# A change to a kernel

A Trainium2 kernel in raw Bass. Each change is traced through the code before it is run; then its result is given, and at the end why.

## The inputs

From the reference program:

~~~python
kernel_name = 'mk_seq_postln_d2_jaxref_r8_7d7fcf'
~~~

The reference program's inputs, by name, type and shape:

~~~text
L0_attn_x: float32 [8, 256, 128]
L0_attn_Wq: float32 [128, 128]
L0_attn_bq: float32 [128]
L0_attn_Wk: float32 [128, 128]
L0_attn_bk: float32 [128]
L0_attn_Wv: float32 [128, 128]
L0_attn_bv: float32 [128]
L0_attn_Wo: float32 [128, 128]
L0_attn_bo: float32 [128]
L0_ffn_Ws: float32 [128, 8]
L0_ffn_bs: float32 [8]
L0_ffn_W1: float32 [8, 128, 512]
L0_ffn_b1: float32 [8, 512]
L0_ffn_W2: float32 [8, 512, 128]
L0_ffn_b2: float32 [8, 128]
L1_attn_Wq: float32 [128, 128]
L1_attn_bq: float32 [128]
L1_attn_Wl: float32 [128, 32]
L1_attn_bl: float32 [32]
L1_attn_Wk: float32 [32, 128]
L1_attn_bk: float32 [128]
L1_attn_Wv: float32 [32, 128]
L1_attn_bv: float32 [128]
L1_attn_Wo: float32 [128, 128]
L1_attn_bo: float32 [128]
L1_ffn_keys: float32 [16, 128]
L1_ffn_w1: float32 [16, 512, 128]
L1_ffn_b1: float32 [16, 512]
L1_ffn_w2: float32 [16, 128, 512]
L1_ffn_b2: float32 [16, 128]
L1_ffn_rw: float32 [16, 128]
L1_ffn_rb: float32 [16]
~~~

## The kernel

This version passes the check below. Parts that the changes do not touch are left out, as marked.

~~~python
from contextlib import ExitStack
import numpy as np
import concourse.bass as bass
from concourse import mybir
F32 = mybir.dt.float32
F16 = mybir.dt.float16
BF16 = mybir.dt.bfloat16
I32 = mybir.dt.int32
ALU = mybir.AluOpType
ACT = mybir.ActivationFunctionType
AX = mybir.AxisListType
P = 128
TOK = 2048
# ... lines 14 to 22 left out
SCALE = float(np.float32(1.0) / np.sqrt(np.float32(HD)))
EPS = 1e-5
E0, E1 = 8, 16
F = 512
NF = F // P
CAP = TOK // E0
TOPK = 4
LAT = 32
CH = 512
NROWS = [E0 * NT, E1 * NT]
KT = [n // P for n in NROWS]
NJT = [E0 * CAP // P, TOK * TOPK // P + E1]
DUMMY = TOK
# ... lines 36 to 42 stand in the diff
            12: [12], 13: [13], 14: [14], 15: [15]}.get(u, [])
def soft_units_alone(u):
    return soft_units(2) + soft_units(3) if u == 1 else soft_units(u + 2) if u > 1 else []
def program(nc, d):
    ctx = ExitStack()
    with ctx:
        def sb(name, shape, dt=F32):
            return ctx.enter_context(nc.sbuf_tensor(name, shape, dt))
        def sem(name):
            return ctx.enter_context(nc.semaphore(name))
        ident = sb("ident", [P, P])
# ... lines 54 to 57 left out
        bits = sb("bits", [P, NBITS // 2 * 4], I32)
# ... lines 59 to 82 left out
        XT = sb("XT", [P, TOK])
# ... lines 84 to 92 left out
        rt1 = sb("rt1", [P, 2, 2 * P])
# ... lines 94 to 115 left out
        eqb = sb("eqb", [P, NT, E0], BF16)
# ... lines 117 to 119 left out
        cnt = sb("cnt", [P, E0], BF16)
# ... lines 121 to 128 left out
        thr = sb("thr", [P, 1])
        thr_wide = sb("thr_wide", [P, P])
        cand = sb("cand", [P, 4])
        need = sb("need", [P, E0])
# ... lines 133 to 144 stand in the diff
        slice_of = [Y[:, :, :], XB[:, :, :]] + [Wflat[:, TOK * i:TOK * (i + 1)].rearrange("p (t c) -> p t c", c=P)
                                                for i in range(2)]
        triX = sb("triX", [P, P + 1], BF16)
        triC = sb("triC", [P, P + 1], BF16)
        same_e = sb("same_e", [P, P], BF16)
        before = sb("before", [P, P], BF16)
# ... lines 151 to 154 left out
        dtok = sb("dtok", [P, 2])
        dexp = sb("dexp", [P, 2, P], F16)
        slot_in = sb("slot_in", [P, P], F16)
        tile_at = sb("tile_at", [P, NJT[1]])
        slot_at = sb("slot_at", [P, NJT[1]])
        pcol = sb("pcol", [P, 4])
        selz = sb("selz", [P, 1 + E1 * NT], BF16)
        nrow = sb("nrow", [P, 2], BF16)
        padi = sb("padi", [P, 2], I32)
        padf = sb("padf", [P, 2])
        padb = sb("padb", [P, 2], BF16)
        lo = sb("lo", [P, 2])
        padp = sb("padp", [P, 2])
# ... lines 168 to 184 stand in the diff
        consts_in = sem("consts_in")
        weights_in = sem("weights_in")
        first_in = sem("first_in")
        x_in = sem("x_in")
# ... lines 189 to 252 left out
        w_in = sem("w_in")
# ... lines 254 to 256 left out
        ne_done = sem("ne_done")
        pad_ready = sem("pad_ready")
        lo_done = sem("lo_done")
        indj_ready = sem("indj_ready")
        ej_done = sem("ej_done")
        ej_ready = sem("ej_ready")
        scratch_in = sem("scratch_in")
        xs_in = [sem("xs_in0"), sem("xs_in1")]
        even_back = sem("even_back")
        odd_back = [sem(f"odd_back{i}") for i in range(4)]
        ind_ready = sem("ind_ready")
# ... lines 268 to 274 stand in the diff
        slice_back = [sem(f"slice_back{i}") for i in range(4)]
        pair_ready = sem("pair_ready")
        slot_open = sem("slot_open")
        tp_done = sem("tp_done")
        xsT_ready = sem("xsT_ready")
        h_done = sem("h_done")
        gelu_done = sem("gelu_done")
# ... lines 282 to 288 stand in the diff
            return (qk, rt1)[par] if lay == 1 else qk
        def st_bank(b, v):
            return bank[(STB + S1B)[v % 4] if last_batch(b) else STB[v % 2]]
        def last_batch(b):
            return isinstance(b, int) and b == NB - 1
        def proj_bank(b, t):
            return bank[2 * b + t if isinstance(b, int) and b < 2 else M5]
        def latent_bank(b):
            return bank[OTB if isinstance(b, int) and b == 1 else M5]
        xs = [d["xs0"], d["xs1"]]
        sums_d = [d["sum00"], d["sum01"]]
        def wait_for(engine, semaphore, value):
            if not (isinstance(value, int) and value <= 0):
# ... lines 302 to 321 stand in the diff
            engine.wait_ge(xn_dve, NT // 2 * n)
            engine.wait_ge(xn_act, NT // 2 * n)
        def is_tile(lay, j):
            return not isinstance(j, int) or 0 <= j < NJT[lay]
        block = ctx.enter_context(nc.Block())
        v4 = lambda t: t[:, :, :].rearrange("p t (h x) -> p t h x", x=HD)
        def rope(engine, lay, b, par):
            g = b + NB * lay
            engine.wait_ge(qkv_ready, 2 * g + 2)
            n = 2 * P // HD
            cos = ropec[:, :, :].unsqueeze(2).to_broadcast([P, 2, n, HD])
            sin = ropes[:, :, :].unsqueeze(2).to_broadcast([P, 2, n, HD])
            hh = HD // 2
            if not isinstance(b, int) or b > 0:
                engine.wait_ge(aug_ready, g)
            for t in range(2):
                engine.tensor_tensor(v4(rt1)[:, t], v4(qk)[:, t], cos[:, t], ALU.mult).then_inc(rope_step, 1)
                engine.tensor_tensor(v4(rt2)[:, t, :, 0:hh], v4(qk)[:, t, :, hh:HD], sin[:, t, :, 0:hh],
                                        ALU.mult).then_inc(rope_step, 1)
                engine.tensor_tensor(v4(rt2)[:, t, :, hh:HD], v4(qk)[:, t, :, 0:hh], sin[:, t, :, hh:HD],
                                        ALU.mult).then_inc(rope_step, 1)
            engine.wait_ge(rope_step, 7 * g + 6)
            engine.tensor_tensor(rt1[:, :, :], rt1[:, :, :], rt2[:, :, :], ALU.add).then_inc(rope_step, 1)
        def build_aug(engine, lay, b, par):
            g = b + NB * lay
            if isinstance(b, int) and b == 1:
                engine.wait_ge(aug_ready, g)
            if lay == 0:
                engine.wait_ge(rope_step, 7 * g + 7)
            else:
                engine.wait_ge(qkv_ready, 2 * g + 2)
            if not (isinstance(b, int) and g < 2):
                engine.wait_ge(tq2_done, 2 * (g - 1))
# ... lines 355 to 357 left out
            for t in range(2):
# ... lines 359 to 362 left out
                if t == 0:
                    engine.tensor_tensor(qout, qin, one, ALU.mult).then_inc(split_step, 1)
                else:
                    engine.tensor_scalar(qout, qin, 1.0, None, ALU.mult).then_inc(split_step, 1)
                engine.tensor_scalar(kout, kin, 1.0, None, ALU.mult).then_inc(split_step, 1)
            engine.memset(A[:, :, 0:H, NROW:NROW + 2], 0.0)
            engine.wait_ge(split_step, 4 * g + 4)
# ... lines 370 to 376 left out
        def _(sp):
            sp.dma_start(XT[:, 0:2 * L], d["xT"][:, 0:2 * L]).then_inc(first_in, 16)
            for n, dst in (("wqkv0", wqkv0), ("braw", braw), ("c_ident", ident), ("c_ropec", ropec),
                           ("c_ropes", ropes), ("c_ident_h", ident_h)):
                sp.dma_start(dst[:], d[n]).then_inc(first_in, 16)
            sp.dma_start(X[:, :, :], d["x"].rearrange("(t p) c -> p t c", p=P)).then_inc(x_in, 16)
            sp.dma_start(XT[:, 2 * L:TOK], d["xT"][:, 2 * L:TOK]).then_inc(x_in, 16)
            for lay in range(2):
                sp.dma_start(bo[lay][:, :], d[f"bo{lay}"].to_broadcast([P, P])).then_inc(weights_in, 16)
                sp.dma_start(wo[lay][:, :], d[f"wo{lay}"]).then_inc(weights_in, 16)
            for dst, src in ((wq1, "wq1"), (wl1, "wl1"), (bl1, "bl1"), (wkv1, "wkv1"), (ws0, "ws0"),
                             (keysT, "keysT"), (rwT, "rwT"), (b2[0], "b2_0"), (b2[1], "b2_1")):
                sp.dma_start(dst[:], d[src]).then_inc(weights_in, 16)
            sp.dma_start(bs0[:, :], d["bs0"].to_broadcast([P, E0])).then_inc(weights_in, 16)
            sp.dma_start(rb[:, :], d["rb"].to_broadcast([P, E1])).then_inc(weights_in, 16)
            for n, dst in (("tri", tri), ("bits", bits), ("triX", triX), ("triC", triC), ("same_e", same_e),
                           ("same_col", same_col), ("before", before), ("pad_before", pad_before), ("first_row", first_row),
                           ("shift", shift), ("cross", cross), ("dtok", dtok), ("dexp", dexp), ("slot_in", slot_in),
                           ("tile_at", tile_at), ("slot_at", slot_at), ("pcol", pcol), ("row_base", row_base)):
                sp.dma_start(dst[:], d["c_" + n]).then_inc(consts_in, 16)
            def expert_weights(lay, e):
                src1 = d[f"w1_{lay}"][bass.ds(e, 1), :, :].rearrange("a p f -> p (a f)")
                src2 = d[f"b1_{lay}"][bass.ds(e, 1), :, :].rearrange("a p f -> p (a f)")
                src3 = d[f"w2_{lay}"][bass.ds(e, 1), :, :].rearrange("a (t p) c -> p (a t) c", p=P)
                at = bass.ds(e, 1)
                sp.dma_start(W[:, at, 0:WB].rearrange("p a f -> p (a f)"), src1).then_inc(w_in, 16)
                sp.dma_start(W[:, at, WB:W2AT].rearrange("p a f -> p (a f)"), src2).then_inc(w_in, 16)
                sp.dma_start(W[:, at, W2AT:WROW].rearrange("p a (t c) -> p (a t) c", c=P), src3).then_inc(w_in, 16)
            def batch_in(lay, b, slot):
                g = b + NB * lay
                if not (isinstance(b, int) and g < 4):
                    sp.wait_ge(proj_done, 2 * (g - 1))
                sp.dma_start(xr[:, slot, :], XT[:, bass.ds(b * L, L)]).then_inc(xr_ready[slot], 16)
            def batches_in(lay):
                n = (E0, E1)[lay] // (NB // 2)
# ... lines 412 to 414 left out
                    expert_weights(lay, e)
                with sp.Fori(2, NB // 2) as bh:
                    batch_in(lay, 2 * bh, 0)
# ... lines 418 to 423 stand in the diff
                normalised(sp, 2 * lay + 1)
                sp.dma_start(tiles(xs[lay][0:TOK, 0:P]), X[:, :, :]).then_inc(xs_in[lay], 16)
                sp.wait_ge(gate_ready, lay + 1)
                if lay == 1:
# ... lines 428 to 433 stand in the diff
                        sp.dma_start(Y[:, :, :], tiles(sums_d[0][0:TOK, :])).then_inc(even_back, 16)
                for c in range(4):
                    at = slice(4 * c, 4 * c + 4)
                    if lay == 0:
                        sp.dma_start(XB[:, at, :], tiles(sums_d[1][CH * c:CH * c + CH, :])).then_inc(odd_back[c], 16)
                    else:
                        for k in range(TOPK):
                            rows = TOK * k + CH * c
                            sp.dma_start(slice_of[k][:, at, :],
                                         tiles(d["parts"][rows:rows + CH, :])).then_inc(slice_back[c], 16)
            sp.wait_ge(x_in, 32)
            batches_in(0)
            sp.wait_ge(zeroed, 2)
            sp.dma_start(xs[0][TOK:ROWS, :], zero[:, 0:P + E0]).then_inc(scratch_in, 16)
            sp.dma_start(xs[1][TOK:TOK + 4 * P, :], d["c_blank"]).then_inc(scratch_in, 16)
            for par in range(2):
                sp.dma_start(sums_d[par].rearrange("(t p) c -> p t c", p=P),
                             zero[:, 0:P].unsqueeze(1).to_broadcast([P, NT + 1, P])).then_inc(scratch_in, 16)
            tokens_out(0)
            sp.wait_ge(xt_act, 4)
            sp.wait_ge(xt_dve, 4)
# ... lines 455 to 457 left out
            for xn, at in ((xn_dve, slice(0, NT // 2)), (xn_act, slice(NT // 2, NT))):
                sp.wait_ge(xn, NT // 2 * 4)
                sp.dma_start(out_v[:, at, :], X[:, at, :]).then_inc(out_done, 16)
            sp.wait_ge(out_done, 32)
        @block.gpsimd
        def _(pool):
# ... lines 464 to 475 left out
            def build_vaug(lay, b, par):
                g = b + NB * lay
                if isinstance(b, int) and b == 0:
                    pool.wait_ge(qkv_ready, 2 * g + 2)
                if not (isinstance(b, int) and g < 2):
                    pool.wait_ge(av_done, 4 * (g - 1))
                v = vraw[par][:, :, :].rearrange("p t (h x) -> p t h x", x=HD)
                one = ones[:, 0:HD].unsqueeze(1).unsqueeze(1).to_broadcast([P, 2, H, HD])
                nc.gpsimd.tensor_tensor(vaug[par][:, :, :, 0:HD], v, one, ALU.mult).then_inc(vaug_ready, 1)
            def stream_and_bias(lay):
                nc.gpsimd.tensor_tensor(XB[:, :, :], X[:, :, :], bo[lay][:, :].unsqueeze(1).to_broadcast([P, NT, P]),
                                        ALU.add).then_inc(xb_ready, 1)
            def pool_iteration(lay, i, par):
                build_vaug(lay, i, par)
                if not (isinstance(i, int) and i > NB - 2):
                    build_aug(pool, lay, i + 1, 1 - par)
                if lay == 0 and not (isinstance(i, int) and i > NB - 3):
                    rope(pool, lay, i + 2, par)
            def gather(lay, q):
                wide = P + (E0, 2 * E1)[lay]
                nc.gpsimd.indirect_dma_start(xg[:, q, 0:wide], None, xs[lay],
# ... lines 497 to 527 stand in the diff
                nc.gpsimd.tensor_scalar(cum[0][:, :, Z:Z + E1],
                                        selz[:, 1:1 + E1 * NT].rearrange("p (e t) -> p t e", t=NT), float(TOK), None,
                                        ALU.mult).then_inc(rank_step, 1)
                for n in range(4):
                    a, sh = n % 2, 1 << n
                    pool.wait_ge(rank_step, n + 1)
                    nc.gpsimd.tensor_tensor(cum[1 - a][:, :, Z:Z + E1], cum[a][:, :, Z:Z + E1],
                                            cum[a][:, :, Z - sh:Z + E1 - sh], ALU.add).then_inc(rank_step, 1)
                pool.wait_ge(rank_step, 5)
                nc.gpsimd.tensor_tensor(dest, cum[0][:, :, Z:Z + E1],
                                        row_base[:, :].unsqueeze(2).to_broadcast([P, NT, E1]),
                                        ALU.add).then_inc(rank_step, 1)
            def choices_joined():
                for c in range(4):
                    at = slice(4 * c, 4 * c + 4)
                    pool.wait_ge(slice_back[c], 64)
                    nc.gpsimd.tensor_tensor(slice_of[2][:, at, :], slice_of[2][:, at, :], slice_of[3][:, at, :],
                                            ALU.add).then_inc(pair_ready, 1)
            pool.wait_ge(first_in, 16 * N_FIRST)
            for lay in range(2):
# ... lines 548 to 564 left out
                if lay == 1:
                    normalised(pool, 3)
                    nc.gpsimd.tensor_tensor(xsq[:, :, :], X[:, :, :], X[:, :, :], ALU.mult).then_inc(xsq_ready, 1)
# ... lines 568 to 575 left out
        def _(pe):
# ... lines 577 to 700 left out
            def front_proj(lay, b, par, t):
# ... lines 702 to 709 left out
                tok = stream(b, par, P * t, P)
# ... lines 711 to 761 left out
            def gate_bias(lay, E):
                pe.wait_ge(gate_ready, lay + 1)
                for c in range(4):
                    for t in range(4):
                        last = nc.tensor.transpose(bank[c][0:E, P * t:P * t + P], gate[:, 4 * c + t, 0:E], ident[:, :])
# ... lines 767 to 773 left out
            def slot_table(lay):
                K = KT[lay]
                pe.wait_ge(sel_ready, lay + 1)
                for k in range(K):
                    nc.tensor.matmul(bank[4 + k][:, 0:P + 1], selz[:, 1 + P * k:1 + P * k + P], triX[:, :], start=True,
                                     stop=False)
                    last = nc.tensor.matmul(bank[4 + k][:, 0:P + 1], selz[:, P * k:P * k + P], triC[:, :],
# ... lines 781 to 788 stand in the diff
                    nc.tensor.matmul(bank[6][:, at], pad_before[:, :], padb[:, k:k + 1], start=False, stop=(k == 0))
                    if k == 1:
                        nc.tensor.matmul(bank[6][:, at], ones_b[:, :], nrow[:, 0:1], start=False, stop=False)
                        nc.tensor.matmul(bank[6][:, at], first_row[:, :], padb[:, 0:1], start=False, stop=True)
                    at = slice(16 + k, 17 + k)
                    last = nc.tensor.matmul(bank[6][:, at], shift[:, :], padb[:, k:k + 1], start=True, stop=(k == 0))
# ... lines 795 to 839 stand in the diff
            pe.wait_ge(bias_step, 7)
            for lay in range(2):
                if lay == 1:
# ... lines 843 to 871 left out
                if lay == 0:
                    pe.wait_ge(prob_ready, 1)
                    nc.tensor.transpose(bank[4][:, 0:P], pr0, ident[:, :]).then_inc(prob_turned, 1)
# ... lines 875 to 879 left out
                    nc.tensor.transpose(bank[4][:, 0:P], thr_wide[:, :], ident[:, :]).then_inc(thr_turned, 1)
# ... lines 881 to 890 left out
                pe.wait_ge(w_in, 48 * (E0 + E1 * lay))
# ... lines 892 to 896 left out
        def _(act):
            def act_iteration(lay, i, par, mx_on, soft_on, front_on, tail_on):
                g = i + NB * lay
                nxt = 1 - par
                for u in range(16):
# ... lines 902 to 909 left out
                    if soft_on:
                        for v in soft_units(u):
# ... lines 912 to 915 left out
                            nc.scalar.activation(prob[:, v % 8, :, :], st_bank(i - 1, v)[:, :], ACT.Exp,
                                                 scale=SCALE).then_inc(exp_done, 1)
# ... lines 918 to 926 left out
                    if u == 7 and tail_on:
                        act.wait_ge(ox_done, g - 1)
                        nc.scalar.copy(oxT[:, :], bank[M7][:, 0:L]).then_inc(ox_ready, 1)
# ... lines 930 to 935 left out
            def ot_evac(lay, b, pair):
# ... lines 937 to 940 left out
                nc.scalar.copy(OT[:, pair, :, :], bank[OTB][:, :]).then_inc(ot_ready, 1)
            def lat_evac(b):
# ... lines 943 to 945 left out
                nc.scalar.activation(latT[0:LAT, :], latent_bank(b)[0:LAT, 0:L], ACT.Identity,
                                     bias=bl1[:, 0:1]).then_inc(lat_ready, 1)
# ... lines 948 to 958 left out
            def front_evac(lay, b, par, t):
# ... lines 960 to 964 left out
                if t == 0 and not (isinstance(b, int) and g < 2):
                    act.wait_ge(vaug_ready, g - 1)
                act.wait_ge(proj_done, 2 * g + t + 1)
                nc.scalar.copy(qk_of(lay, par)[:, t, :], proj_bank(b, t)[:, 0:2 * P])
                nc.scalar.copy(vraw[par][:, t, :], proj_bank(b, t)[:, 2 * P:3 * P]).then_inc(qkv_ready, 1)
            def std(n):
# ... lines 971 to 973 left out
                for t in range(NT // 2, NT):
                    nc.scalar.activation(X[:, t, :], Y[:, t, :], ACT.Identity, bias=nmr[:, t:t + 1],
                                         scale=rstd[:, t:t + 1]).then_inc(xn_act, 1)
            def turn_evac(n):
                for c in range(0, 4, 2):
                    act.wait_ge(xt_done, 4 * n + c + 1)
                    nc.scalar.copy(XT[:, CH * c:CH * c + CH], bank[c][:, :]).then_inc(xt_act, 1)
            def gates_evac(lay, E):
# ... lines 982 to 1012 stand in the diff
                    act.wait_ge(weights_in, 16 * N_WEIGHT)
                    lat_evac(0)
                front_evac(lay, 0, 0, 0)
# ... lines 1016 to 1024 left out
                with act.Fori(1, NB // 2 - 1) as ih:
# ... lines 1026 to 1037 left out
                act.wait_ge(w_in, 48 * (E0 + E1 * lay))
                act.wait_ge(ej_ready, lay + 1)
# ... lines 1040 to 1045 left out
        def _(dve):
            steps = [0]
            def step(ins):
                steps[0] += 1
                ins.then_inc(rstep, 1)
                dve.wait_ge(rstep, steps[0])
            def dve_iteration(lay, i, par, mx_on, soft_on, front_on, tail_on):
                g = i + NB * lay
                nxt = 1 - par
                for u in range(16):
# ... lines 1056 to 1063 left out
                    if u == 10 and tail_on:
                        dve.wait_ge(pj_done, g - 1)
                        at = bass.ds(2 * (i - 2), 2)
                        nc.vector.tensor_tensor(Y[:, at, :], bank[M7][:, 0:2 * P].rearrange("p (t c) -> p t c", t=2),
                                                XB[:, at, :], ALU.add).then_inc(y_ready, 1)
# ... lines 1069 to 1079 left out
                if mx_on:
                    dve.wait_ge(s1_used, 16 * g + 16)
                    nc.vector.tensor_scalar(mneg[:, :, :], mx[:, :, :], -1.0 / MUNIT, None, ALU.mult).then_inc(m_step, 1)
# ... lines 1083 to 1085 left out
                    nc.vector.tensor_tensor(aug[par][:, :, 0:H, NROW + 1], mneg[:, :, :], aug[par][:, :, 0:H, NROW],
                                            ALU.subtract).then_inc(m_ready, 1)
# ... lines 1088 to 1119 left out
            def layernorm(n, src):
# ... lines 1121 to 1134 left out
                for t in range(NT // 2):
                    nc.vector.tensor_scalar(X[:, t, :], src[:, t, :], rstd[:, t:t + 1], nmr[:, t:t + 1], ALU.mult,
                                            ALU.add).then_inc(xn_dve, 1)
            def turn_evac(n):
                for c in range(1, 4, 2):
                    dve.wait_ge(xt_done, 4 * n + c + 1)
                    nc.vector.tensor_copy(XT[:, CH * c:CH * c + CH], bank[c][:, :]).then_inc(xt_dve, 1)
            def bc(ap, E):
                return ap.unsqueeze(2).to_broadcast([P, NT, E])
            def select_first_layer():
# ... lines 1145 to 1151 left out
                nc.vector.tensor_tensor(lgv, lgv, bc(col[:, :], E), ALU.subtract).then_inc(lsh_ready, 1)
# ... lines 1153 to 1155 left out
                nc.vector.tensor_tensor(prv, prv, bc(col2[:, :], E), ALU.mult).then_inc(prob_ready, 1)
# ... lines 1157 to 1159 left out
                base = steps[0]
                with dve.Fori(0, NBITS // 2 // 3) as it:
                    for u in range(3):
# ... lines 1163 to 1173 left out
                        nc.vector.scalar_tensor_tensor(out=cand[:, 0:3], in0=bank[6][:, 0:3], scalar=float(CAP),
                                                       in1=cand[:, 0:3], op0=ALU.is_ge, op1=ALU.mult).then_inc(rstep, 1)
# ... lines 1176 to 1179 left out
                nc.vector.tensor_copy(thr_wide[:, :], thr[:, 0:1].to_broadcast([P, P])).then_inc(thr_ready, 1)
# ... lines 1181 to 1184 left out
                with nc.allow_low_precision(reason="counts up to 16"):
                    nc.vector.tensor_reduce(cnt[:, 0:E], by_e(gtm[:, :, 0:E]), AX.X, ALU.add).then_inc(cnt_ready, 1)
# ... lines 1187 to 1197 left out
                nc.vector.tensor_tensor(gv, gtm[:, :, 0:E], prv, ALU.mult).then_inc(gate_ready, 1)
            def select_second_layer():
# ... lines 1200 to 1210 left out
                nc.vector.tensor_tensor(lg[:, :, :], score[:, :, :], bc(top8[:, :, 0], E),
                                        ALU.subtract).then_inc(lsh_ready, 1)
# ... lines 1213 to 1225 left out
                step(nc.vector.tensor_tensor(gtm[:, :, :], gtm[:, :, :], eqm[:, :, :], ALU.add))
# ... lines 1227 to 1230 left out
                step(nc.vector.tensor_tensor(gtm[:, :, :], gtm[:, :, :], pr[:, :, :], ALU.mult))
                step(nc.vector.tensor_reduce(col2[:, :], gtm[:, :, :], AX.X, ALU.add))
                step(nc.vector.reciprocal(col2[:, :], col2[:, :]))
                nc.vector.tensor_tensor(gate[:, :, 0:E], gtm[:, :, :], bc(col2[:, :], E), ALU.mult).then_inc(gate_ready, 1)
            def sums(lay):
                dve.wait_ge(xs_in[lay], 32)
                for c in range(4):
                    dve.wait_ge(gb_done, 4 * lay + c + 1)
                    nc.vector.tensor_tensor(X[:, 4 * c:4 * c + 4, :], bank[c][:, :].rearrange("p (t c) -> p t c", c=P),
                                            X[:, 4 * c:4 * c + 4, :], ALU.add).then_inc(biased, 1)
                dve.wait_ge(biased, 4 * lay + 4)
            def slot_table(lay):
                K, J = KT[lay], NJT[lay]
                dve.wait_ge(rh_done, lay + 1)
# ... lines 1245 to 1251 stand in the diff
                nc.vector.tensor_copy(padb[:, 0:K], padi[:, 0:K]).then_inc(pad_ready, 1)
                dve.wait_ge(lo_done, lay + 1)
                nc.vector.tensor_copy(lo[:, 0:K], bank[6][:, 8:8 + K])
                step(nc.vector.tensor_copy(padp[:, 0:K], bank[6][:, 16:16 + K]))
                step(nc.vector.tensor_tensor(lom[:, 0:K, 0:J], lo[:, 0:K].unsqueeze(2).to_broadcast([P, K, J]),
                                             tile_at[:, 0:J].unsqueeze(1).to_broadcast([P, K, J]), ALU.subtract))
                nc.vector.tensor_scalar(indj[:, 0:K, 0:J], lom[:, 0:K, 0:J], 0.0, None, ALU.is_le).then_inc(indj_ready, 1)
# ... lines 1259 to 1310 stand in the diff
            nc.vector.memset(latT[LAT:LAT + 1, :], 1.0).then_inc(zeroed, 1)
            dve.wait_ge(first_in, 16 * N_FIRST)
            dve.wait_ge(zeroed, 2)
# ... lines 1314 to 1317 left out
            bias_next(nc.vector.tensor_tensor(brest[:, :], braw[:, :], bpart[0][:, :], ALU.subtract), 2)
            bias_next(nc.vector.tensor_copy(bpart[1][:, :], brest[:, :]), 3)
            bias_next(nc.vector.tensor_tensor(bpart[2][:, :], brest[:, :], bpart[1][:, :], ALU.subtract), 4)
            bias_next(nc.vector.tensor_scalar(brest[:, :], bpart[0][:, :], ident[0:3, 0:1], None, ALU.mult), 5)
            for r in range(1, 3):
                out = bsplit if r == 2 else brest
                bias_next(nc.vector.scalar_tensor_tensor(out=out[:, :], in0=bpart[r][:, :], scalar=ident[0:3, r:r + 1],
                                                         in1=brest[:, :], op0=ALU.mult, op1=ALU.add), 5 + r)
            for lay in range(2):
# ... lines 1327 to 1347 left out
                else:
                    nc.vector.tensor_tensor(ksq[:, :], keysT[:, :], keysT[:, :], ALU.mult).then_inc(wr_ready, 1)
                    nc.vector.scalar_tensor_tensor(out=wr1[:, :], in0=keysT[:, :], scalar=2.0, in1=rwT[:, :],
                                                   op0=ALU.mult, op1=ALU.add).then_inc(wr_ready, 1)
# ... lines 1352 to 1382 left out
def shape_constants():
# ... lines 1384 to 1386 left out
    lay = lambda a: np.ascontiguousarray(a.reshape(2, P, HD).transpose(1, 0, 2))
# ... lines 1388 to 1392 left out
    return {
# ... lines 1394 to 1399 left out
        "c_blank": np.concatenate([np.zeros((4 * P, P + E1)), np.tile(TOPK * TOK + np.arange(4 * P)[:, None], (1, E1))],
# ... lines 1401 to 1404 left out
        "c_bits": np.tile(bit[None, :], (P, 1)),
# ... lines 1406 to 1408 left out
def kernel(**inputs):
# ... lines 1410 to 1414 left out
    row = lambda v: v.reshape(1, -1)
# ... lines 1416 to 1454 left out
    d["parts"] = nc.dram_tensor("parts", (TOPK * TOK + 4 * P, P), F32, kind="Internal").ap()
# ... lines 1456 to 1459 left out
~~~

## The check

Each version is built for the chip and then run in the instruction-level simulator with its race detector on. The run must end, and the outputs must be finite and agree with the reference within bounds. A version can fail by a data race, a semaphore race, a deadlock, NaN or inf, wrong values, a read of memory that it has not written, or a refusal by the build. The simulator fills memory that was never written with NaN and refuses most reads of bytes that still belong to an earlier tile.

## Change 1, to the kernel above

~~~diff
--- before.py
+++ after.py
@@ -36,7 +36,8 @@
 ROWS = TOK + P
 WB, W2AT = F, F + NF
 WROW = W2AT + F
-AHEAD = 4
+FIRST, LAST = -6, 4
+PADT = 4
 NBITS = 30
 def soft_units(u):
     return {2: [0], 3: [1], 4: [2], 5: [3], 6: [4], 7: [5, 6], 8: [7], 9: [8], 10: [9], 11: [10, 11],
@@ -133,12 +134,12 @@
         gateT = XT[0:E1, :]
         W = sb("W", [P, E1, WROW])
         flat = prob[:, :, :, :].rearrange("p a b c -> p (a b c)")
-        cuts = np.cumsum([0, 4 * W2AT, 4 * (P + 2 * E1), 2 * NF * P])
+        cuts = np.cumsum([0, 4 * W2AT, 4 * (P + 2 * E1)])
         part = [flat[:, int(a):int(b)] for a, b in zip(cuts[:-1], cuts[1:])]
         wc = part[0].rearrange("p (s f) -> p s f", s=4)
         xg = part[1].rearrange("p (s c) -> p s c", s=4)
-        hid = part[2].rearrange("p (s f c) -> p s f c", s=2, f=NF)
-        xsT = rt1[:, :, 0:P]
+        hid = XT[:, :].rearrange("p (s f c) -> p s f c", s=4, f=NF)
+        xsT = rt1[:, :, :].rearrange("p a (b c) -> p (a b) c", c=P)
         yo = rt2[:, :, :].rearrange("p a (b c) -> p (a b) c", c=P)
         zero = sb("zero", [P, P + E1])
         Wflat = W[:, :, :].rearrange("p e r -> p (e r)")
@@ -168,17 +169,15 @@
         lom = sb("lom", [P, 2, NJT[1]])
         RH = sb("RH", [P, 2, P + 1], F16)
         indj = sb("indj", [P, 2, NJT[1]], F16)
-        ej_out = sb("ej_out", [P, NJT[1] + 4], I32)
-        ej_gate = sb("ej_gate", [P, NJT[1]], I32)
-        gcol = sb("gcol", [P, 4])
-        ej_in = sb("ej_in", [P, NJT[1] + 4], I32)
+        ej_tab = sb("ej_tab", [P, NJT[1] + 2 * PADT], I32)
+        gcol = sb("gcol", [P, 8])
         ind = sb("ind", [P, 2, 2, P], F16)
         hit = sb("hit", [P, 2, P])
         tok = sb("tok", [P, 2, 1])
         tpad = sb("tpad", [P, 2, 1])
         idx_all = sb("idx_all", [P, NJT[0]], I32)
         idx_g = sb("idx_g", [P, 4], I32)
-        idx_s = sb("idx_s", [P, 4], I32)
+        idx_s = sb("idx_s", [P, 8], I32)
         bank = [ctx.enter_context(nc.psum_tensor(f"bank{i}", [P, 512], F32)) for i in range(8)]
         half = [b[:, :].bitcast(F16) for b in bank]
         S1B, STB, OTB, M5, M6, M7 = (0, 1), (2, 3), 4, 5, 6, 7
@@ -268,7 +267,7 @@
         list_done = sem("list_done")
         lstep = sem("lstep")
         idx_ready = sem("idx_ready")
-        wc_ready = sem("wc_ready")
+        wc_in = [sem(f"wc_in{i}") for i in range(4)]
         gathered = [sem(f"gathered{i}") for i in range(4)]
         scattered = [sem(f"scattered{i}") for i in range(4)]
         rank_step = sem("rank_step")
@@ -282,7 +281,6 @@
         eo_done = sem("eo_done")
         yo_ready = sem("yo_ready")
         gcol_ready = sem("gcol_ready")
-        idx_s_ready = sem("idx_s_ready")
         out_done = sem("out_done")
         N_FIRST, N_CONST, N_WEIGHT = 7, 18, 15
         def qk_of(lay, par):
@@ -302,20 +300,24 @@
                 engine.wait_ge(semaphore, value)
         def slot_steps(lay, engine, step):
             J = NJT[lay]
-            for j in range(-AHEAD, 4):
-                step(j, j % 4)
-            with engine.Fori(0, (J - 8) // 8) as jh:
-                for s in range(8):
-                    step(8 * jh + 4 + s, s % 4)
-            for j in range(J - 4, J + 1):
-                step(j, j % 4)
-        def tile_expert(engine, lay, table, at, s, regs):
-            top = (E0, E1)[lay] - 1
-            if isinstance(at, int):
-                return engine.value_load(table[0:1, at:at + 1], min_val=0, max_val=top)
-            if s == 0:
-                engine.load(regs, table[0:1, bass.ds(at, 4)])
-            return engine.snap(regs[s], min_val=0, max_val=top)
+            n = (J - 10) // 8
+            for j in range(FIRST, 4):
+                step(j, j % 8)
+            if n:
+                with engine.Fori(0, n) as jh:
+                    for u in range(8):
+                        step(8 * jh + 4 + u, (4 + u) % 8)
+            for j in range(4 + 8 * n, J + LAST):
+                step(j, j % 8)
+        def tile_expert(engine, lay, j, by, s, regs):
+            if lay == 0:
+                return (j + by) // (CAP // P)
+            at = j + by + PADT
+            if isinstance(j, int):
+                return engine.value_load(ej_tab[0:1, at:at + 1], min_val=0, max_val=E1 - 1)
+            if s % 4 == 0:
+                engine.load(regs, ej_tab[0:1, bass.ds(at, 4)])
+            return engine.snap(regs[s % 4], min_val=0, max_val=E1 - 1)
         def landed(engine, kd, q):
             wait_for(engine, scattered[q], 4 * (kd - q) + 16)
         def normalised(engine, n):
@@ -418,6 +420,12 @@
                     batch_in(lay, 2 * bh + 1, 1)
                     for e in range(n):
                         expert_weights(lay, n * bh + e)
+            sp_experts = [sp.alloc_register(f"sp_expert{i}") for i in range(4)]
+            def expert_in(t, s):
+                e = tile_expert(sp, 1, t, 0, s, sp_experts)
+                if not (isinstance(t, int) and t < 4):
+                    sp.wait_ge(gelu_done, t + NJT[0] - 3)
+                sp.dma_start(wc[:, s, :], W[:, bass.ds(e, 1), 0:W2AT].rearrange("p a f -> p (a f)")).then_inc(wc_in[s], 16)
             def tokens_out(lay):
                 E = (E0, E1)[lay]
                 tiles = lambda ap: ap.rearrange("(t p) c -> p t c", p=P)
@@ -428,6 +436,16 @@
                     sp.wait_ge(rank_step, 6)
                     E = 2 * E1
                 sp.dma_start(tiles(xs[lay][0:TOK, P:P + E]), gate[:, :, 0:E]).then_inc(xs_in[lay], 16)
+                if lay == 1:
+                    sp.wait_ge(ej_ready, 2)
+                    sp.wait_ge(w_in, 48 * (E0 + E1))
+                    for t in range(4):
+                        expert_in(t, t)
+                    with sp.Fori(0, (NJT[1] - 8) // 4) as th:
+                        for u in range(4):
+                            expert_in(4 * th + 4 + u, u)
+                    for t in range(NJT[1] - 4, NJT[1]):
+                        expert_in(t, t % 4)
                 for q in (0, 2, 1, 3):
                     sp.wait_ge(scattered[q], 4 * (NJT[0] + NJT[1] * lay))
                     if lay == 0 and q == 2:
@@ -497,31 +515,25 @@
                                              bass.IndirectOffsetOnAxis(idx_g[:, q:q + 1], 0)
                                              ).then_inc(gathered[q], 16)
             def pool_slots(lay, j, s):
-                kd = j + NJT[0] * lay
-                q = (s - 1) % 4
-                if not (is_tile(lay, j - 1) or is_tile(lay, j + AHEAD)):
-                    return
-                if is_tile(lay, j + AHEAD):
-                    pool.wait_ge(idx_ready, kd + AHEAD + 1)
-                    if lay == 1:
+                k = j + NJT[0] * lay
+                if is_tile(lay, j + 4):
+                    pool.wait_ge(idx_ready, k + 5)
+                    pool.sem_inc(slot_open)
+                    gather(lay, s % 4)
+                if is_tile(lay, j - 4):
+                    pool.wait_ge(yo_ready, k - 3)
+                    if lay == 0:
+                        landed(pool, k - 6, (s - 6) % 4)
                         pool.sem_inc(slot_open)
-                        gather(lay, s)
-                if is_tile(lay, j - 1):
-                    pool.wait_ge(yo_ready, kd)
-                    pool.wait_ge(idx_s_ready, kd)
-                    if lay == 0:
-                        landed(pool, kd - 3, (s - 3) % 4)
-                if lay == 0 or is_tile(lay, j - 1):
-                    pool.sem_inc(slot_open)
-                if lay == 0 and is_tile(lay, j + AHEAD):
-                    gather(lay, s)
-                if is_tile(lay, j - 1):
-                    row = bass.IndirectOffsetOnAxis(idx_s[:, q:q + 1], 0)
-                    if lay == 0:
-                        nc.gpsimd.indirect_dma_start(sums_d[(s - 1) % 2], row, yo[:, q, :], None,
-                                                     compute_op=ALU.add).then_inc(scattered[q], 16)
+                        nc.gpsimd.indirect_dma_start(sums_d[s % 2],
+                                                     bass.IndirectOffsetOnAxis(idx_all[:, j - 4:j - 3], 0),
+                                                     yo[:, s % 4, :], None,
+                                                     compute_op=ALU.add).then_inc(scattered[s % 4], 16)
                     else:
-                        nc.gpsimd.indirect_dma_start(d["parts"], row, yo[:, q, :], None).then_inc(scattered[q], 16)
+                        q = (s - 4) % 8
+                        pool.sem_inc(slot_open)
+                        nc.gpsimd.indirect_dma_start(d["parts"], bass.IndirectOffsetOnAxis(idx_s[:, q:q + 1], 0),
+                                                     yo[:, s % 4, :], None).then_inc(scattered[s % 4], 16)
             def place_of_each_choice():
                 Z = E1 // 2
                 pool.wait_ge(sel_ready, 2)
@@ -781,8 +793,13 @@
                                             start=False, stop=True)
                 last.then_inc(rh_done, 1)
                 pe.wait_ge(nrow_ready, lay + 1)
+                if lay == 0:
+                    nc.tensor.matmul(bank[6][:, 8:9], before[:, :], nrow[:, 0:1], start=True,
+                                     stop=True).then_inc(lo_done, 1)
+                    pe.wait_ge(ej_ready, 1)
+                    return
                 nc.tensor.matmul(bank[6][:, 0:K], same_e[:, :], nrow[:, 0:K], start=True, stop=True).then_inc(ne_done, 1)
-                pe.wait_ge(pad_ready, lay + 1)
+                pe.wait_ge(pad_ready, 1)
                 for k in range(K):
                     at = slice(8 + k, 9 + k)
                     nc.tensor.matmul(bank[6][:, at], before[:, :], nrow[:, k:k + 1], start=True, stop=False)
@@ -795,45 +812,49 @@
                     if k == 1:
                         last = nc.tensor.matmul(bank[6][:, at], cross[:, :], padb[:, 0:1], start=False, stop=True)
                 last.then_inc(lo_done, 1)
-                pe.wait_ge(indj_ready, lay + 1)
+                pe.wait_ge(indj_ready, 1)
                 for k in range(K):
                     last = nc.tensor.matmul(bank[6][:, P:P + NJT[lay]], dexp[:, k, :], indj[:, k, 0:NJT[lay]],
                                             start=(k == 0), stop=(k == K - 1))
                 last.then_inc(ej_done, 1)
-                pe.wait_ge(ej_ready, lay + 1)
+                pe.wait_ge(ej_ready, 2)
             pe_experts = [pe.alloc_register(f"pe_expert{i}") for i in range(4)]
+            def slot_bank(base, q):
+                return bank[base + q % 2][:, 0:P]
             def pe_slots(lay, j, s):
-                kd = j + NJT[0] * lay
-                if is_tile(lay, j + 1):
-                    q = (s + 1) % 4
-                    pe.wait_ge(gathered[q], 4 * (kd + 1 - q) + 16)
-                    wait_for(pe, xsT_ready, kd)
-                    nc.tensor.transpose(bank[(s + 1) % 2][:, 0:P], xg[:, q, 0:P], ident[:, :]).then_inc(tp_done, 1)
+                k = j + NJT[0] * lay
+                if is_tile(lay, j + 2):
+                    q = (s + 2) % 4
+                    pe.wait_ge(gathered[q], 4 * (k + 2 - q) + 16)
+                    wait_for(pe, xsT_ready, k + 1)
+                    nc.tensor.transpose(slot_bank(0, q), xg[:, q, 0:P], ident[:, :]).then_inc(tp_done, 1)
                 if is_tile(lay, j):
-                    pe.wait_ge(xsT_ready, kd + 1)
-                    pe.wait_ge(wc_ready, kd + 1)
-                    wait_for(pe, gelu_done, kd - 1)
+                    pe.wait_ge(xsT_ready, k + 1)
+                    if lay == 1:
+                        pe.wait_ge(wc_in[s % 4], 4 * (j - s % 4) + 16)
+                    wait_for(pe, gelu_done, k - 1)
                     for f in range(NF):
-                        last = nc.tensor.matmul(bank[2 + s % 2][:, P * f:P * f + P], wc[:, s, P * f:P * f + P],
-                                                xsT[:, s % 2, :], start=True, stop=True)
+                        w1 = wc[:, s % 4, P * f:P * f + P] if lay else W[:, j // (CAP // P), P * f:P * f + P]
+                        last = nc.tensor.matmul(bank[2 + s % 2][:, P * f:P * f + P], w1, xsT[:, s % 4, :],
+                                                start=True, stop=True)
                     last.then_inc(h_done, 1)
-                if is_tile(lay, j + AHEAD):
-                    q = (s + AHEAD) % 2
-                    pe.wait_ge(ind_ready, kd + AHEAD + 1)
-                    wait_for(pe, idx_ready, kd + AHEAD - 1)
-                    for k in range(KT[lay]):
-                        last = nc.tensor.matmul(bank[6 + q][:, 0:P + 1], ind[:, q, k, :], RH[:, k, :], start=(k == 0),
-                                                stop=(k == KT[lay] - 1))
+                if is_tile(lay, j + 5):
+                    q = (s + 5) % 2
+                    pe.wait_ge(ind_ready, k + 6)
+                    wait_for(pe, idx_ready, k + 4)
+                    for c in range(KT[lay]):
+                        last = nc.tensor.matmul(bank[4 + q][:, 0:P + 1], ind[:, q, c, :], RH[:, c, :], start=(c == 0),
+                                                stop=(c == KT[lay] - 1))
                     last.then_inc(list_done, 1)
-                if is_tile(lay, j - 1):
-                    q = (s - 1) % 2
-                    e = tile_expert(pe, lay, ej_out, j, s, pe_experts)
-                    pe.wait_ge(gelu_done, kd)
-                    wait_for(pe, yo_ready, kd - 2)
+                if is_tile(lay, j - 2):
+                    q = (s - 2) % 4
+                    e = tile_expert(pe, lay, j, -2, s, pe_experts)
+                    pe.wait_ge(gelu_done, k - 1)
+                    wait_for(pe, yo_ready, k - 3)
                     for f in range(NF):
-                        last = nc.tensor.matmul(bank[4 + q][:, 0:P], hid[:, q, f, :],
-                                                W[:, bass.ds(e, 1), W2AT + P * f:W2AT + P * f + P],
-                                                start=(f == 0), stop=(f == NF - 1))
+                        at = slice(W2AT + P * f, W2AT + P * f + P)
+                        w2 = W[:, bass.ds(e, 1), at] if lay else W[:, e, at]
+                        last = nc.tensor.matmul(slot_bank(6, q), hid[:, q, f, :], w2, start=(f == 0), stop=(f == NF - 1))
                     last.then_inc(eo_done, 1)
             pe.wait_ge(first_in, 16 * N_FIRST)
             pe.wait_ge(zeroed, 2)
@@ -982,31 +1003,29 @@
                 for c in range(4):
                     act.wait_ge(gt_done, 4 * lay + c + 1)
                     nc.scalar.copy(gateT[0:E, CH * c:CH * c + CH], bank[c][0:E, :]).then_inc(gt_ready, 1)
-            act_experts = [act.alloc_register(f"act_expert{i}") for i in range(4)]
             def act_slots(lay, j, s):
-                kd = j + NJT[0] * lay
-                if is_tile(lay, j + 1):
-                    act.wait_ge(tp_done, kd + 2)
-                    wait_for(act, h_done, kd)
-                    nc.scalar.copy(xsT[:, (s + 1) % 2, :], bank[(s + 1) % 2][:, 0:P]).then_inc(xsT_ready, 1)
+                k = j + NJT[0] * lay
+                if is_tile(lay, j + 2):
+                    q = (s + 2) % 4
+                    act.wait_ge(tp_done, k + 3)
+                    wait_for(act, h_done, k - 1)
+                    nc.scalar.copy(xsT[:, q, :], bank[q % 2][:, 0:P]).then_inc(xsT_ready, 1)
                 if is_tile(lay, j):
-                    act.wait_ge(h_done, kd + 1)
-                    wait_for(act, eo_done, kd - 1)
+                    q = s % 4
+                    act.wait_ge(h_done, k + 1)
+                    wait_for(act, eo_done, k - 3)
                     for f in range(NF):
-                        last = nc.scalar.activation(hid[:, s % 2, f, :], bank[2 + s % 2][:, P * f:P * f + P],
-                                                    (ACT.Gelu_apprx_tanh, ACT.Gelu)[lay],
-                                                    bias=wc[:, s, WB + f:WB + f + 1])
+                        b1 = wc[:, q, WB + f:WB + f + 1] if lay else W[:, j // (CAP // P), WB + f:WB + f + 1]
+                        last = nc.scalar.activation(hid[:, q, f, :], bank[2 + q % 2][:, P * f:P * f + P],
+                                                    (ACT.Gelu_apprx_tanh, ACT.Gelu)[lay], bias=b1)
                     last.then_inc(gelu_done, 1)
-                if is_tile(lay, j - 1):
-                    q = (s - 1) % 4
-                    act.wait_ge(gcol_ready, kd)
-                    landed(act, kd - 5, q)
-                    act.wait_ge(eo_done, kd)
-                    nc.scalar.activation(yo[:, q, :], bank[4 + q % 2][:, 0:P], ACT.Copy,
-                                         scale=gcol[:, q:q + 1]).then_inc(yo_ready, 1)
-                if is_tile(lay, j + 2):
-                    e = tile_expert(act, lay, ej_in, j + 4, s, act_experts)
-                    nc.scalar.copy(wc[:, (s + 2) % 4, :], W[:, bass.ds(e, 1), 0:W2AT]).then_inc(wc_ready, 1)
+                if is_tile(lay, j - 3):
+                    q = (s - 3) % 4
+                    act.wait_ge(gcol_ready, k - 2)
+                    landed(act, k - 7, q)
+                    act.wait_ge(eo_done, k - 2)
+                    nc.scalar.activation(yo[:, q, :], bank[6 + q % 2][:, 0:P], ACT.Copy,
+                                         scale=gcol[:, (s - 3) % 8:(s - 3) % 8 + 1]).then_inc(yo_ready, 1)
             act.wait_ge(zeroed, 2)
             for lay in range(2):
                 if lay == 1:
@@ -1245,7 +1264,16 @@
                 for k in range(K):
                     last = nc.vector.tensor_copy(nrow[:, k:k + 1], bank[4 + k][:, P:P + 1])
                 last.then_inc(nrow_ready, 1)
-                dve.wait_ge(ne_done, lay + 1)
+                if lay == 0:
+                    nc.vector.tensor_copy(RH[:, 0, 0:P], bank[4][:, 0:P])
+                    nc.vector.tensor_copy(RH[:, 0, P:P + 1], dtok[:, 0:1])
+                    dve.wait_ge(lo_done, 1)
+                    step(nc.vector.tensor_copy(lo[:, 0:1], bank[6][:, 8:9]))
+                    nc.vector.tensor_tensor(lom[:, 0, 0:J], lo[:, 0:1].to_broadcast([P, J]), tile_at[:, 0:J],
+                                            ALU.subtract).then_inc(ej_ready, 1)
+                    dve.wait_ge(ej_ready, 1)
+                    return
+                dve.wait_ge(ne_done, 1)
                 step(nc.vector.tensor_scalar(padf[:, 0:K], bank[6][:, 0:K], -1.0, float(TOK), ALU.mult, ALU.add))
                 step(nc.vector.tensor_copy(padi[:, 0:K], padf[:, 0:K]))
                 step(nc.vector.tensor_scalar(padi[:, 0:K], padi[:, 0:K], P - 1, None, ALU.bitwise_and))
@@ -1259,52 +1287,43 @@
                 for k in range(K):
                     nc.vector.tensor_scalar(RH[:, k, 0:P], bank[4 + k][:, 0:P], padp[:, k:k + 1], None, ALU.add)
                 step(nc.vector.tensor_copy(RH[:, 0:K, P], dtok[:, 0:K]))
-                dve.wait_ge(ej_done, lay + 1)
-                nc.vector.tensor_copy(ej_in[:, 2:2 + J], bank[6][:, P:P + J])
-                nc.vector.tensor_copy(ej_gate[:, 0:J], bank[6][:, P:P + J])
-                nc.vector.tensor_copy(ej_out[:, 1:1 + J], bank[6][:, P:P + J]).then_inc(ej_ready, 1)
-                dve.wait_ge(ej_ready, lay + 1)
+                dve.wait_ge(ej_done, 1)
+                nc.vector.tensor_copy(ej_tab[:, PADT:PADT + J], bank[6][:, P:P + J]).then_inc(ej_ready, 1)
+                dve.wait_ge(ej_ready, 2)
             dve_experts = [dve.alloc_register(f"dve_expert{i}") for i in range(4)]
             def dve_slots(lay, j, s):
-                kd = j + NJT[0] * lay
-                if is_tile(lay, j + AHEAD):
-                    q = (s + AHEAD) % 2
-                    wait_for(dve, list_done, kd + AHEAD - 1)
-                    for k in range(KT[lay]):
-                        last = nc.vector.tensor_scalar(ind[:, q, k, :], slot_in[:, :],
-                                                       lom[:, k, bass.ds(j + AHEAD, 1)], None, ALU.is_ge)
-                    last.then_inc(ind_ready, 1)
-                if is_tile(lay, j):
-                    e = tile_expert(dve, lay, ej_gate, j, s, dve_experts)
-                    dve.wait_ge(gathered[s], 4 * (kd - s) + 16)
-                    wait_for(dve, yo_ready, kd - 3)
-                    nc.vector.tensor_copy(gcol[:, s:s + 1], xg[:, s, bass.ds(e + P, 1)]).then_inc(gcol_ready, 1)
-                    if lay == 1:
-                        landed(dve, kd - 4, s)
-                        nc.vector.tensor_copy(idx_s[:, s:s + 1],
-                                              xg[:, s, bass.ds(e + P + E1, 1)]).then_inc(idx_s_ready, 1)
-                if is_tile(lay, j + AHEAD):
-                    q, at = (s + AHEAD) % 2, bass.ds(j + AHEAD, 1)
-                    pad_at = s if lay == 1 else 0
-                    k2 = 2 * (kd + AHEAD)
-                    dve.wait_ge(list_done, kd + AHEAD + 1)
-                    nc.vector.tensor_scalar(hit[:, q, :], bank[6 + q][:, 0:P], slot_at[:, at], bank[6 + q][:, P:P + 1],
+                k = j + NJT[0] * lay
+                if is_tile(lay, j + 4):
+                    q, at = s % 2, bass.ds(j + 4, 1)
+                    pad_at = s % 4 if lay == 1 else 0
+                    dve.wait_ge(list_done, k + 5)
+                    nc.vector.tensor_scalar(hit[:, q, :], bank[4 + q][:, 0:P], slot_at[:, at], bank[4 + q][:, P:P + 1],
                                             ALU.is_le, ALU.add, accum_out=tok[:, q, :]).then_inc(lstep, 1)
-                    dve.wait_ge(lstep, k2 + 1)
-                    if lay == 0 and is_tile(lay, j - 1):
-                        landed(dve, kd - 5, (s - 1) % 4)
+                    dve.wait_ge(lstep, 2 * (k + 4) + 1)
                     nc.vector.scalar_tensor_tensor(out=tpad[:, q, :], in0=tok[:, q, :], scalar=float(DUMMY),
-                                                   in1=pcol[:, pad_at:pad_at + 1], op0=ALU.is_ge, op1=ALU.mult).then_inc(lstep, 1)
-                    dve.wait_ge(lstep, k2 + 2)
+                                                   in1=pcol[:, pad_at:pad_at + 1], op0=ALU.is_ge,
+                                                   op1=ALU.mult).then_inc(lstep, 1)
+                    dve.wait_ge(lstep, 2 * (k + 4) + 2)
                     if lay == 0:
                         nc.vector.tensor_tensor(idx_all[:, at], tok[:, q, :], tpad[:, q, :], ALU.add)
-                    nc.vector.tensor_tensor(idx_g[:, (s + AHEAD) % 4:(s + AHEAD) % 4 + 1], tok[:, q, :], tpad[:, q, :],
+                    nc.vector.tensor_tensor(idx_g[:, s % 4:s % 4 + 1], tok[:, q, :], tpad[:, q, :],
                                             ALU.add).then_inc(idx_ready, 1)
-                if lay == 0 and is_tile(lay, j - 1):
-                    if not is_tile(lay, j + AHEAD):
-                        landed(dve, kd - 5, (s - 1) % 4)
-                    nc.vector.tensor_copy(idx_s[:, (s - 1) % 4:(s - 1) % 4 + 1],
-                                          idx_all[:, bass.ds(j - 1, 1)]).then_inc(idx_s_ready, 1)
+                if is_tile(lay, j + 6):
+                    q = s % 2
+                    wait_for(dve, list_done, k + 5)
+                    for c in range(KT[lay]):
+                        last = nc.vector.tensor_scalar(ind[:, q, c, :], slot_in[:, :],
+                                                       lom[:, c, bass.ds(j + 6, 1)], None, ALU.is_ge)
+                    last.then_inc(ind_ready, 1)
+                if is_tile(lay, j + 2):
+                    q, q8 = (s + 2) % 4, (s + 2) % 8
+                    e = tile_expert(dve, lay, j, 2, s, dve_experts)
+                    dve.wait_ge(gathered[q], 4 * (k + 2 - q) + 16)
+                    if lay == 1:
+                        landed(dve, k - 6, q)
+                        nc.vector.tensor_copy(idx_s[:, q8:q8 + 1], xg[:, q, bass.ds(e + P + E1, 1)])
+                    wait_for(dve, yo_ready, k - 5)
+                    nc.vector.tensor_copy(gcol[:, q8:q8 + 1], xg[:, q, bass.ds(e + P, 1)]).then_inc(gcol_ready, 1)
             nc.vector.memset(selz[:, 0:1], 0.0)
             for i in range(2):
                 nc.vector.memset(cum[i][:, :, 0:E1 // 2], 0.0)
~~~

### Trace

1. Hunks in order.
- Constants: `AHEAD` goes; `FIRST, LAST = -6, 4`, `PADT = 4`.
- `hid` moves to `XT` (4 slots); `xsT` gets 4 slots in `rt1`.
- `ej_tab` replaces three tables; `gcol` and `idx_s` get 8 columns.
- `wc_in[4]` replaces `wc_ready`; `idx_s_ready` goes.
- `slot_steps` passes `s` mod 8; `tile_expert` is static in layer 0.
- SP: `expert_in` DMAs `W` into `wc` in layer 1.
- Pool: gather of tile j+4, scatter of tile j-4, indices `idx_all` or `idx_s`.
- PE: short layer-0 table; transposes to banks 0/1, list to 4/5, output to 6/7.
- ACT: copy j+2, gelu j, `yo` j-3.
- DVE: short layer-0 table; index j+4, `ind` j+6, `gcol` j+2.

2. Loops. `CAP` = 256, NJT = [16, 64+16 = 80].
- Layer 0: n = 0, so j runs -6..19 as Python ints. `(j + by) // 2` and `idx_all[:, j - 4:j - 3]` are static.
- Layer 1: n = 8; the loop covers j = 4..67 and the tail 68..83. In the loop the tiles span 0 (j-4) to 73 (j+6), all valid.
- `ej_tab` width is 88, written at 4..83. PE loads at s%4 = 0, at = j+2: j = 4 reads 6..9 (tiles 2..5), j = 64 reads 66..69. DVE at = j+6 reads 10..13 up to 70..73. SP reads t+4, 8..79 in its loop. All lie in the written range.

3. `xg` reuse: is the gather of tile j+4 ordered after the readers of tile j in slot s%4? Pool waits `idx_ready >= k + 5`, raised at DVE step j.
- The DVE reads of tile j (`gcol`, `idx_s`) are at step j-2, earlier in the DVE queue.
- The PE transpose of tile j is at PE step j-2. DVE step j waits `list_done >= k + 5`, the list matmul of tile j+4 at PE step j-1, after that transpose. The Trainium skill (PSUM — Partial Sum Buffer) says matmuls start and complete in program order, so `list_done` covers the transpose.

4. Banks.
- 0/1: the transpose of tile T waits `xsT_ready >= k + 1`, the copy of tile T-2 from that bank.
- 2/3: `gelu_done >= k - 1` covers tile j-2.
- 4/5: the list matmul of T = j+5 waits `idx_ready >= k + 4`, so tile T-2's `hit` has been read.
- 6/7: the output of T = j-2 waits `yo_ready >= k - 3`, tile j-4.
- First list matmul (j = -5) overwrites bank 4 that DVE read for `RH` and `nrow`: PE waits `ej_ready >= 1` (layer 0) or `>= 2`, raised later in the DVE queue. The same waits cover bank 6 `lo` and the table.
- Layer-0 `RH` copy from bank 4 runs beside the PE `before` matmul into bank 6: different banks.

5. Other rings.
- `xsT` slot: `h_done >= k - 1` is tile j-2 = T-4.
- `hid` slot: `eo_done >= k - 3` is tile j-4.
- `yo` slot: `landed(act, k - 7, q)`; for k = 7, q = 0: 4·0+16 = 16, tile 0's scatter. For k = 3: 4·(-4)+16 = 0, skipped correctly.
- `gcol` column: T = j+2 waits `yo_ready >= k - 5`, tile j-6 = T-8.
- `idx_s` column: `landed(dve, k - 6, q)` is tile T-8, and (k-6)%4 = (s+2)%4 = q. The scatter reads it after `yo_ready`, which follows `gcol_ready`, raised after the `idx_s` write.
- `idx_g` column s%4 at step j: the gather of tile j was awaited by DVE at step j-2 through `gathered[q]`.
- `ind`: `list_done >= k + 5` is tile T-2.
- Layer-0 accumulate: tile j-4 into `sums_d[s % 2]` waits `landed(pool, k - 6, ...)`, the previous scatter into the same tensor.

6. Two DMAs in flight on one semaphore? `gathered[q]`: the next gather follows DVE's wait on the former. `scattered[q]`: tile T's scatter follows `yo_ready`, which followed `landed` on T-4. `wc_in[s]`: tile t waits `gelu_done >= t + 16 - 3`, tile t-4, which follows PE's wait on `wc_in`. ACT's bias read of `wc` comes through `h_done`, and the overwrite follows `gelu_done`.

7. Deadlock, one middle step j. PE step j needs: gather j+2 (Pool j-2), xsT j (ACT j-2), gelu j-2, ind j+5 (DVE j-1), idx j+3 (DVE j-1), yo j-4 (ACT j-1), and in layer 1 `wc_in` of tile j (SP, after gelu j-4). DVE step j needs list j+4 (PE j-1), gather j+2, scatter j-6 (Pool j-2), yo j-6. ACT step j needs tp j+2 and h j (PE j), eo j-3 (PE j-1), gcol j-3, scatter j-7 (Pool j-3). Pool step j needs idx j+4 (DVE j), yo j-4 (ACT j-1). Every edge points to the same or an earlier step without a cycle. The counts `ne_done`, `pad_ready`, `indj_ready`, `ej_done` are now raised once and awaited at 1; `lo_done` and `ej_ready` reach 2. `act.wait_ge(ej_ready, lay + 1)` is still met.

8. `hid` now lives in `XT`, all 2048 columns on 128 partitions, and `gateT = XT[0:E1, :]` aliases it. Is the first gelu write ordered after the readers of `gateT`? `gates_evac` writes it on ACT itself; the readers are in `gate_bias` on PE, whose matmul lines are left out. If `gate_bias` precedes the slots on PE, `h_done` orders it. The call order is left out. DVE's `sums` waits `xs_in[lay] >= 32` and `gb_done` and reads banks 0..3, which the slots also use in the passing version. After the slots, `turn_evac` rewrites `XT` following PE transposes that come after the output matmuls. `batch_in` reads of `XT` end before `proj_done`.

9. Layer-0 expert index. The removed table computed `ej` and padding; the new code assumes each expert has exactly `CAP` = 256 tokens, two tiles each, so padding is 0 and `padp` is 0. The selection uses a threshold at `float(CAP)` with tie handling (`need`, `eqb`), which fits exact capacity, and NJT[0] = E0·CAP/P has no spare tile. `lom = lo - tile_at` keeps the old formula.

10. `expert_in` writes `wc`, part of `prob`, after `ej_ready >= 2`, long after attention's last use through the gate chain; `w_in >= 48·24` covers the `W` source. SP's register load of `ej_tab` follows `ej_ready >= 2`. `slice_of` overwrites `W` only after all four `scattered` waits. The new operand is a register offset on an SBUF DMA source in a free dimension; the Trainium skill does not say whether the build accepts it. `wc[:, s, :]` is [128, 516] on both sides, fp32, no cast.

11. Same-engine reads. In DVE layer 0, `lo` is stepped before `lom`, and `dve.wait_ge(ej_ready, 1)` precedes the `ind` reads. `idx_all` is written before the `idx_ready` instruction and read by Pool eight steps later. `hit`/`tok` reuse is fenced by `lstep`. PE's layer-0 read of `W` follows `w_in >= 48 * E0`.

12. Weighing. No printed line shows a certain fault. The riskiest new access is the gather overwriting `xg` after PE's transpose, closed by `dve.wait_ge(list_done, k + 5)` ahead of `idx_ready`; next is `hid` over `gateT`, resting on left-out order, then the register-offset SBUF DMA at build. The forecast is a pass.

Verdict before the run: it passes the check (chance of passing: 62 in 100).

### Result

The version passed the check. It also gave the right result on a Trainium2 chip.

## Why change 1 passed

A near version failed with a data race:

~~~text
PsumBankConflict: PSUM bank conflict (core 0): PE WRITE(bank0) and the earlier Activation READ(bank0) both use PSUM bank 0, partitions 0-31, and nothing orders them: the earlier instruction is Activation instruction #245 and engine PE is only synchronized with Activation instructions through #244.
Prior Instruction I-6341 : ACT TensorCopy wait:S[tp_done]>=1 out=[dt.float32@rt1_set:[[512, 128], [1, 128]]] in=[dt.float32@bank0_set:[[512, 128], [1, 128]]]  update:S[xsT_ready]++1
[cut]
~~~

From that version to this one:

~~~diff
--- before.py
+++ after.py
@@ -821,5 +821,5 @@
             pe_experts = [pe.alloc_register(f"pe_expert{i}") for i in range(4)]
             def slot_bank(base, q):
-                return bank[base + q % 2][:, P * (q // 2):P * (q // 2) + P]
+                return bank[base + q % 2][:, 0:P]
             def pe_slots(lay, j, s):
                 k = j + NJT[0] * lay
@@ -827,5 +827,5 @@
                     q = (s + 2) % 4
                     pe.wait_ge(gathered[q], 4 * (k + 2 - q) + 16)
-                    wait_for(pe, xsT_ready, k - 1)
+                    wait_for(pe, xsT_ready, k + 1)
                     nc.tensor.transpose(slot_bank(0, q), xg[:, q, 0:P], ident[:, :]).then_inc(tp_done, 1)
                 if is_tile(lay, j):
@@ -851,5 +851,5 @@
                     e = tile_expert(pe, lay, j, -2, s, pe_experts)
                     pe.wait_ge(gelu_done, k - 1)
-                    wait_for(pe, yo_ready, k - 5)
+                    wait_for(pe, yo_ready, k - 3)
                     for f in range(NF):
                         at = slice(W2AT + P * f, W2AT + P * f + P)
@@ -1010,5 +1010,5 @@
                     act.wait_ge(tp_done, k + 3)
                     wait_for(act, h_done, k - 1)
-                    nc.scalar.copy(xsT[:, q, :], bank[q % 2][:, P * (q // 2):P * (q // 2) + P]).then_inc(xsT_ready, 1)
+                    nc.scalar.copy(xsT[:, q, :], bank[q % 2][:, 0:P]).then_inc(xsT_ready, 1)
                 if is_tile(lay, j):
                     q = s % 4
@@ -1025,5 +1025,5 @@
                     landed(act, k - 7, q)
                     act.wait_ge(eo_done, k - 2)
-                    nc.scalar.activation(yo[:, q, :], bank[6 + q % 2][:, P * (q // 2):P * (q // 2) + P], ACT.Copy,
+                    nc.scalar.activation(yo[:, q, :], bank[6 + q % 2][:, 0:P], ACT.Copy,
                                          scale=gcol[:, (s - 3) % 8:(s - 3) % 8 + 1]).then_inc(yo_ready, 1)
             act.wait_ge(zeroed, 2)
~~~

The weakest place is PSUM bank reuse in the deeper slot pipeline. `slot_bank(0, q)` puts tiles T and T-2 in the same bank. The rule is from the Trainium skill, "PSUM — Partial Sum Buffer": two engines on one bank and 32-partition quadrant collide even at different columns, so the guard must go by bank.

The near version gave four slots two banks, in columns `P * (q // 2)`, and waited `xsT_ready >= k - 1`, which is the copy of tile T-4. For tile 2, k = 0, the value is -1 and `wait_for` skips it. The transpose into bank0 columns 128..255 was then unordered against the ACT copy of tile 0 from columns 0..127. The message names that copy: I-6341, waiting `tp_done>=1`, reading `bank0_set` and writing `rt1_set`. The message is cut before it names the PE write, but the code leaves one candidate: between tile 0's transpose and PE's first wait for `xsT_ready >= 1` in step j = 0, the only write into bank 0 is tile 2's transpose.

In this version `wait_for(pe, xsT_ready, k + 1)` gives 1 for tile 2, so tile 0's copy has completed. The kernel before the change had the same guard: tile j+1 waited `xsT_ready >= kd`, which is T-2.

Banks 6/7 had the same fault with `yo_ready >= k - 5` (T-4; not run to that point). Now `k - 3` covers tile j-4, which is T-2 for T = j-2.

The trace in hindsight. Step 4 decided it: it took `xsT_ready >= k + 1` and `yo_ready >= k - 3` as the reads of tile T-2 from the same bank, the two waits the near version lacked. Step 12 ranked the `xg` gather as the riskiest access, while the near run points to banks 0/1. Step 8 (`hid` over `gateT`) rested on left-out call order, and step 9 inferred exactly 256 tokens per expert from partly left-out selection code. Step 10 left open the register-offset SBUF DMA source. The pass and the correct chip result settle these three for the tested inputs.

To carry over. When a pipeline is deepened and several slots share PSUM banks, check that each TensorE write waits for the last read of that bank by another engine, not only the last read of the same columns. Compute the wait value for the first tiles, where a value of 0 or less is skipped.
